# A change to a kernel

A Trainium2 kernel in raw Bass. Each change is traced through the code before it is run; then its result is given, and at the end why.

## The inputs

The reference program's inputs, by name, type and shape:

~~~text
x: float32 [16, 256, 512]
ctx_1024: float32 [16, 256, 512]
L0_attn_ln_gamma: float32 [512]
L0_attn_ln_beta: float32 [512]
L0_attn_Wq: float32 [512, 512]
L0_attn_bq: float32 [512]
L0_attn_Wk: float32 [512, 512]
L0_attn_bk: float32 [512]
L0_attn_Wv: float32 [512, 512]
L0_attn_bv: float32 [512]
L0_attn_Wo: float32 [512, 512]
L0_attn_bo: float32 [512]
L0_xattn_Wq: float32 [512, 1024]
L0_xattn_Wk: float32 [512, 1024]
L0_xattn_Wv: float32 [512, 1024]
L0_xattn_Wo: float32 [1024, 512]
L0_ffn_Wr: float32 [512, 8]
L0_ffn_W1: float32 [8, 512, 2048]
L0_ffn_b1: float32 [8, 2048]
L0_ffn_W2: float32 [8, 2048, 512]
L0_ffn_b2: float32 [8, 512]
~~~

## The kernel

This version passes the check below. Parts that the changes do not touch are left out, as marked.

~~~python
from contextlib import ExitStack
import concourse.bass as bass
from concourse import mybir
P = 128
F32 = mybir.dt.float32
F32R = mybir.dt.float32r
BF16 = mybir.dt.bfloat16
I32 = mybir.dt.int32
ALU = mybir.AluOpType
ACT = mybir.ActivationFunctionType
AX = mybir.AxisListType
EPS = 1e-5
MASKED = -1e30
B, L, D = 16, 256, 512
T = L // P
KT = D // P
HEADS = 16
# ... lines 18 to 20 left out
def fp(ap):
    return ap.bitcast(F32)
# ... lines 23 to 33 left out
def stand(eng, sem, value, stood):
    eng.wait_ge(sem, value)
    eng.sem_inc(stood, 1)
D1 = D // HEADS
# ... lines 38 to 57 left out
    return sum(n for n, by in map(spare_uses, steps) if by in released_by)
# ... lines 59 to 66 left out
        bank, before = self.n % 2, self.past[self.n]
# ... lines 68 to 71 left out
def self_attention(nc, x, gamma, beta, weights, biases, rope, x1, ahead):
    with ExitStack() as ctx:
        def sb(name, shape, dt=F32):
            return ctx.enter_context(nc.sbuf_tensor(name, shape, dt))
        def sem(name):
            return ctx.enter_context(nc.semaphore(name))
        def banks(name, n):
            return [ctx.enter_context(nc.psum_tensor(f"{name}{i}", [P, 512], F32)) for i in range(n)]
        halves = [[sb(f"a_w{e}{i}", [P, KT, D], F32R) for e in "hl"] for i in range(4)]
        wh, wl = [w[0] for w in halves], [w[1] for w in halves]
        bias = [sb(f"a_bias{i}", [P, D]) for i in range(4)]
        ident = sb("a_ident", [P, P])
        identb = sb("a_identb", [P, P], BF16)
        causal = sb("a_causal", [P, P], BF16)
        tables = sb("a_rope", [P, 2, 2, T, D1])
# ... lines 87 to 92 stand in the diff
            scaled = [sctx.enter_context(nc.sbuf_tensor(f"a_scaled{i}", [P, KT, D], F32)) for i in range(3)]
            gcol = sctx.enter_context(nc.sbuf_tensor("a_gcol", [P, KT], F32))
# ... lines 95 to 100 stand in the diff
            w_hi = sctx.enter_context(nc.semaphore("a_w_hi"))
            rep_ready = sctx.enter_context(nc.semaphore("a_rep_ready"))
            bw_ready = sctx.enter_context(nc.semaphore("a_bw_ready"))
            block = sctx.enter_context(nc.Block())
# ... lines 105 to 118 stand in the diff
                pool.memset(identb[:, :], 0.0).then_inc(made, 1)
                pool.memset(causal[:, :], 0.0).then_inc(made, 1)
                pool.memset(half[:, :], -0.5)
                pool.memset(acc[:, :, :], 0.0)
                pool.memset(o[:, :, :], 0.0)
                pool.wait_ge(made, 3)
                pool.affine_select(ident[:, :], ident[:, :], [[-1, P]], ALU.not_equal, 1.0, base=0, channel_multiplier=1)
                pool.affine_select(identb[:, :], identb[:, :], [[-1, P]], ALU.not_equal, 1.0, base=0, channel_multiplier=1)
# ... lines 127 to 148 stand in the diff
                    act.wait_ge(w_in[i], 16)
                    if i < 3:
                        act.wait_ge(w_scaled, i + 1)
                    act.activation(wh[i][:, :, :], (raw[i] if i == 3 else scaled[i])[:, :, :], ACT.Copy).then_inc(w_hi, 1)
            @block.tensor
            def _(pe):
                pe.wait_ge(rep_ready, 1)
                for i in range(3):
                    pe.wait_ge(w_in[i], 16)
                    bank = (F_ps[0], F_ps[1], S_ps[0])[i]
# ... lines 159 to 165 stand in the diff
        turned = [sb(f"a_turned{i}", [P, D]) for i in range(2)]
        stack = [[sb(f"a_stack{i}{t}", [P, HEADS, 4, D1], F32R) for t in range(T)] for i in range(2)]
        stackT = [sb(f"a_stackT{i}", [P, HEADS, L], F32R) for i in range(2)]
        v = [sb(f"a_v{t}", [P, HEADS, 2, D1], F32R) for t in range(T)]
        vfull = [sb(f"a_vfull{t}", [P, D]) for t in range(T)]
        negmax = sb("a_negmax", [P, 2, 4])
        probs = [sb(f"a_probs{i}", [P, 512]) for i in range(2)]
        sums = sb("a_sums", [P, T, HEADS])
        pTh = [sb(f"a_pTh{i}", [P, 4, P], F32R) for i in range(2)]
        pTl = [sb(f"a_pTl{i}", [P, 4, P], F32R) for i in range(2)]
        rsum = sb("a_rsum", [P, T, 4])
        osum = sb("a_osum", [P, T, 4, D1])
        oTh = [sb(f"a_oTh{t}", [P, KT, P], F32R) for t in range(T)]
        oTl = [sb(f"a_oTl{t}", [P, KT, P], F32R) for t in range(T)]
        bn = sb("a_bn", [P, 2, T, 6])
# ... lines 181 to 191 stand in the diff
                                for by in (("dve", "act"), ("dve",), ("act",))))
        def spare_first():
            return SpareBanks(0, 0, 0)
        def spare_last():
            return spare(B - 1, LAST1)
        def wait_spare(eng, before, first):
            by, count = before
            if not (first and isinstance(count, int) and count <= 0):
                eng.wait_ge(s["f_" + by], count)
# ... lines 201 to 208 stand in the diff
                sp.dma_start(x1[b + 1].rearrange("(t p) d -> p t d", p=P), acc[:, :, :]).then_inc(s["out_done"], 16)
            def load_acc(b):
# ... lines 211 to 217 stand in the diff
                store(b - 1)
                load_acc(b)
            load_xs(B - 1, spare(B - 2, to_nz).ready)
            for b in (B - 2, B - 1):
                store(b - 1)
                load_acc(b)
            sp.wait_ge(s["f_ready"], spare(B - 1).ready)
            for destination, source, arrived in ahead:
                sp.dma_start(destination, source).then_inc(arrived, 16)
            store(B - 1)
            sp.wait_ge(s["out_done"], 16 * (B + 1))
        @block.gpsimd
        def _(pool):
            pool.sem_inc(s["turned_ready"], 2)
            pool.sem_inc(s["base_ready"], 1)
            def rsqrt(own, which, ready):
                pool.tensor_scalar(ve[:, which, :], mv[:, which, :, 1], EPS, None, ALU.add).then_inc(s["own_pool"], 1)
                pool.wait_ge(s["own_pool"], own.next())
                pool.tensor_tensor(rstd[:, which, :], ve[:, which, :], half[:, :], ALU.pow).then_inc(ready, 1)
            def turn(own, by_dve, n, i):
# ... lines 238 to 242 left out
                pool.wait_ge(s["f_dve"], by_dve)
                pool.wait_ge(s["turned_ready"], n + 1)
                pool.tensor_tensor(turn_cos[:, :].rearrange("p (h d) -> p h d", h=HEADS),
                                   biased[i % 2][:, :].rearrange("p (h d) -> p h d", h=HEADS), cos, ALU.mult)
                for e in range(2):
                    last = pool.tensor_tensor(sn[:, :, :, e], b4[:, :, :, 1 - e],
                                              sin[:, :, e].unsqueeze(1).to_broadcast([P, HEADS, D1 // 2]), ALU.mult)
                last.then_inc(s["own_pool"], 1)
                pool.wait_ge(s["turned_lo"], n)
                pool.wait_ge(s["own_pool"], own.next())
                pool.tensor_tensor(turned[i % 2][:, :], turn_cos[:, :], turn_sin[:, :], ALU.add).then_inc(s["turned_ready"], 1)
            def body(b, order, ring, own):
                for step in order:
# ... lines 256 to 258 left out
                    if step[0] == "nstat":
                        stand(pool, s["stat"], b + step[1] + 1, s["stood"])
                        rsqrt(own, 0, s["rstd_ready"])
# ... lines 262 to 264 left out
                    elif step[0] == "pstat":
                        stand(pool, s["stat2"], b + 1, s["stood"])
                        rsqrt(own, 1, s["rstd2_ready"])
                    elif step[0] == "base":
                        pool.wait_ge(s["acc_in"], 16 * (b + 1))
                        pool.tensor_tensor(acc[:, :, :], acc[:, :, :], bias[3][:, :].unsqueeze(1).to_broadcast([P, T, D]),
                                           ALU.add).then_inc(s["base_ready"], 1)
# ... lines 272 to 278 left out
        def _(act):
            act.sem_inc(s["exp_done"], 2)
            def body(b, order, ring):
                u0 = NU1 * b
                for step in order:
                    n, by = spare_uses(step)
                    uses = [ring.next(by) for _ in range(n)]
                    if step[0] == "S":
                        u = step[1]
                        t, heads, g = UNITS1[u]
                        act.wait_ge(s["max_ready"], u0 + u + 1)
                        act.wait_ge(s["t_ready"], u0 + u + 1)
                        nj = P * (t + 1)
                        for j, h in enumerate(heads):
                            last = act.activation(probs[u % 2][:, j * nj:(j + 1) * nj], S_ps[u % 2][:, j * nj:(j + 1) * nj],
                                                  ACT.Exp, bias=negmax[:, u % 2, j:j + 1], accum_out=sums[:, t, h:h + 1])
                        last.then_inc(s["exp_done"], 1)
                    elif step[0] == "T":
                        u = step[1]
                        act.wait_ge(s["t_ready"], u0 + u + 3)
                        act.wait_ge(s["pv_done"], u0 + u + 1)
                        act.activation(pTh[u % 2][:, :, :], T_ps[u % 2][:, :], ACT.Copy).then_inc(s["p_hi"], 1)
                    elif step[0] == "nz":
                        for j, (bank, ready, _) in enumerate(uses):
                            act.wait_ge(s["f_ready"], ready)
                            act.activation(zh[:, 2 * j:2 * j + 2, :], F_ps[bank][:, :], ACT.Copy).then_inc(s["z_hi"], 1)
                    elif step[0] == "nstack":
                        i = step[1]
                        w, t = i % 2, i // 2
                        act.wait_ge(s["turned_ready"], 4 * (b + 1) + i + 3)
                        places = stack[w][t][:, :, 0:2, :] if w == 0 else stack[w][t][:, :, 0:4:2, :]
                        act.activation(places, turned[i % 2][:, :].rearrange("p (h d) -> p h d", h=HEADS).unsqueeze(2)
                                       .to_broadcast([P, HEADS, 2, D1]), ACT.Copy).then_inc(s["turned_hi"], 1)
                    elif step[0] == "nturn":
                        g, w = step[1:]
                        for t, (bank, ready, _) in enumerate(uses if w == 0 else []):
                            act.wait_ge(s["f_ready"], ready)
                            act.activation(stackT[w][:, 4 * g:4 * g + 4, t * P:(t + 1) * P], F_ps[bank][:, :]
                                           .rearrange("p (h q) -> p h q", h=4), ACT.Copy).then_inc(s["f_act"], 1)
                    elif step == ("nval", 0):
                        filled = ring.made["dve"]
                    elif step[0] in ("split", "nsplit"):
                        t = step[1]
                        act.wait_ge(s["pv_done"], NU1 * (b + (step[0] == "nsplit")) + 2)
                        act.wait_ge(s["f_dve"], filled if t == 0 else spare(b).made["dve"] - after(ORDER1, ("nval", 1)))
                        act.activation(v[t][:, :, 0, :], vfull[t][:, :].rearrange("p (h d) -> p h d", h=HEADS), ACT.Copy).then_inc(s["v_hi"], 1)
                    elif step[0] == "pot":
                        t = step[1]
                        bank, ready, _ = uses[0]
                        act.wait_ge(s["f_ready"], ready)
                        act.activation(oTh[t][:, :, :], F_ps[bank][:, :], ACT.Copy).then_inc(s["ot_hi"], 1)
# ... lines 330 to 335 left out
        def _(dve):
            dve.sem_inc(s["turned_lo"], 2)
            dve.sem_inc(s["v_lo"], 2)
            dve.sem_inc(s["p_lo"], 2)
            dve.sem_inc(s["o_ready"], 2)
            def own_step(own, last):
                last.then_inc(s["own_dve"], 1)
                stand(dve, s["own_dve"], own.next(), s["stood"])
            def outputs(b, g, own):
                dve.wait_ge(s["pv_done"], NU1 * b + 3 * g + 3 + 2)
                dve.wait_ge(s["o_ready"], 4 * b + g + 2)
# ... lines 347 to 349 left out
                dve.tensor_tensor(o[:, :, 4 * D1 * g:4 * D1 * (g + 1)].rearrange("p t (h d) -> p t h d", h=4), osum[:, :, :, :],
                                  rsum[:, :, :].unsqueeze(3).to_broadcast([P, T, 4, D1]), ALU.mult).then_inc(s["o_ready"], 1)
            def body(b, order, ring, own):
                u0 = NU1 * b
                for step in order:
# ... lines 355 to 366 left out
                        dve.tensor_tensor(pTl[u % 2][:, :, :], T_ps[u % 2][:, :].rearrange("p (a q) -> p a q", a=4), fp(pTh[u % 2][:, :, :]), ALU.subtract).then_inc(s["p_lo"], 1)
# ... lines 368 to 378 left out
                    elif step[0] in ("nnorm", "pnorm"):
                        which, rows, n, done = (0, xs, b + step[1] + 1, "z_ready") if step[0] == "nnorm" else (1, acc, b + 1, "out_ready")
# ... lines 381 to 395 left out
                        dve.tensor_tensor(biased[i % 2][:, :], F_ps[bank][:, :], bias[i % 2][:, :], ALU.add).then_inc(s["f_dve"], 1)
# ... lines 397 to 403 left out
                        dve.tensor_tensor(vfull[t][:, :], F_ps[bank][:, :], bias[2][:, :], ALU.add).then_inc(s["f_dve"], 1)
# ... lines 405 to 413 left out
                        dve.tensor_tensor(oTl[t][:, :, :], F_ps[bank][:, :].rearrange("p (a q) -> p a q", a=KT), fp(oTh[t][:, :, :]), ALU.subtract).then_inc(s["f_dve"], 1)
# ... lines 415 to 419 left out
                        dve.scalar_tensor_tensor(acc[:, t, :], acc[:, t, :], 2.0, F_ps[bank][:, :], ALU.mult, ALU.add).then_inc(s["f_dve"], 1)
# ... lines 421 to 434 left out
            def turned_lo(b, i):
# ... lines 436 to 447 left out
        def _(pe):
            pe.sem_inc(s["t_ready"], 2)
            pe.sem_inc(s["pv_done"], 2)
            def body(b, order, ring, first):
                u0 = NU1 * b
                split = {}
                for step in order:
                    n, by = spare_uses(step)
                    uses = [ring.next(by) for _ in range(n)]
                    if step[0] == "S":
# ... lines 458 to 460 left out
                        pe.wait_ge(s["exp_done"], u0 + u + 1)
                        if u == 0:
                            pe.wait_ge(s["f_act"], spare(b).made["act"])
                            pe.wait_ge(s["f_dve"], spare(b).made["dve"] - after(ORDER1, ("nturn", 3, 1)))
# ... lines 465 to 467 left out
                        pe.matmul(S_ps[u % 2][:, :].rearrange("p (h j) -> p h j", j=nj)[:, :, nj - P:nj], identb[:, :],
                                  causal[:, :].unsqueeze(1).to_broadcast([P, len(heads), P]), start=False, stop=True).then_inc(s["s_ready"], 1)
                    elif step[0] == "T":
                        u = step[1]
                        pe.wait_ge(s["exp_done"], u0 + u + 3)
                        pe.wait_ge(s["p_lo"], u0 + u + 1)
                        for a in range(4):
                            last = pe.transpose(T_ps[u % 2][:, a * P:(a + 1) * P], probs[u % 2][:, a * P:(a + 1) * P], ident[:, :])
                        last.then_inc(s["t_ready"], 1)
                    elif step[0] == "V":
                        u = step[1]
                        t, heads, g = UNITS1[u]
                        pe.wait_ge(s["p_lo"], u0 + u + 3)
                        if u < T:
                            pe.wait_ge(s["v_lo"], 2 * b + u + 1 + 2)
                        if u % 3 == 0:
                            pe.wait_ge(s["o_ready"], 4 * b + g + 1)
# ... lines 485 to 490 left out
                        last.then_inc(s["pv_done"], 1)
                    elif step[0] == "nz":
                        pe.wait_ge(s["z_ready"], b + 2)
                        for j, (bank, _, before) in enumerate(uses):
                            wait_spare(pe, before, first)
                            for a in range(2):
                                for t in range(T):
                                    k = 2 * j + a
                                    last = pe.transpose(F_ps[bank][:, a * L + t * P:a * L + (t + 1) * P],
                                                        xs[:, t, k * P:(k + 1) * P], ident[:, :])
                            last.then_inc(s["f_ready"], 1)
                    elif step[0] == "nproj" or step[0] == "nval":
# ... lines 503 to 506 left out
                        if step == ("nproj", 0):
                            pe.wait_ge(s["f_dve"], ring.made["dve"] - 1)
                        for k in range(KT):
                            last = product3(pe, F_ps[bank][:, :], (zh[:, k, t * P:(t + 1) * P], zl[:, k, t * P:(t + 1) * P]),
                                            (wh[w][:, k, :], wl[w][:, k, :]), k == 0, k == KT - 1)
                        last.then_inc(s["f_ready"], 1)
                    elif step[0] == "nturn":
                        g, w = step[1:]
                        if (g, w) == (0, 0):
                            pe.wait_ge(s["turned_lo"], 4 * (b + 2) + 2)
                        for t, (bank, _, before) in enumerate(uses):
                            wait_spare(pe, before, first)
                            for a in range(4):
                                last = pe.transpose(F_ps[bank][:, a * P:(a + 1) * P], fp(stack[w][t][:, 4 * g + a, :, :]), ident[:, :])
                            last.then_inc(s["f_ready"], 1)
                    elif step[0] == "pot":
# ... lines 523 to 526 left out
                        pe.wait_ge(s["o_ready"], 4 * b + 2)
                        for k in range(KT):
                            last = pe.transpose(F_ps[bank][:, k * P:(k + 1) * P], o[:, t, k * P:(k + 1) * P], ident[:, :])
                        last.then_inc(s["f_ready"], 1)
                    elif step[0] == "py":
# ... lines 532 to 534 left out
                        pe.wait_ge(s["f_dve"], split[t])
                        for k in range(KT):
                            last = product3(pe, F_ps[bank][:, :], (oTh[t][:, k, :], oTl[t][:, k, :]),
                                            (wh[3][:, k, :], wl[3][:, k, :]), k == 0, k == KT - 1)
                        last.then_inc(s["f_ready"], 1)
# ... lines 540 to 546 left out
PAIRS = HEADS // 2
WINDOW = 128
ORDER2 = []
for _m in range(PAIRS - 1):
# ... lines 551 to 561 left out
def cross_attention(nc, x1, context, weights, x2, x2T, pooled_out, raw, w_in):
    with ExitStack() as ctx:
        def sb(name, shape, dt=F32):
            return ctx.enter_context(nc.sbuf_tensor(name, shape, dt))
        def sem(name):
            return ctx.enter_context(nc.semaphore(name))
        def banks(name, n):
            return [ctx.enter_context(nc.psum_tensor(f"{name}{i}", [P, 512], F32)) for i in range(n)]
        xs = sb("c_xs", [P, 2, T, D])
# ... lines 571 to 575 left out
        rows = [KT, KT, KT, PAIRS]
        cols = [EMBED, EMBED, EMBED, D]
        wh = [sb(f"c_wh{i}", [P, rows[i], cols[i]], F32R) for i in range(4)]
        wl = [sb(f"c_wl{i}", [P, rows[i], cols[i]], F32R) for i in range(4)]
# ... lines 580 to 582 left out
        half = sb("c_half", [P, T])
        pooled = sb("c_pooled", [P, KT, B + 1])
        qh = [sb(f"c_qh{i}", [P, 2, L], F32R) for i in range(2)]
        ql = [sb(f"c_ql{i}", [P, 2, L], F32R) for i in range(2)]
        kh = [sb(f"c_kh{i}", [P, L], F32R) for i in range(2)]
        kl = [sb(f"c_kl{i}", [P, L], F32R) for i in range(2)]
        acc = sb("c_acc", [P, T, D])
# ... lines 590 to 605 stand in the diff
                    last = pool.memset(m[:, :], 0.0)
                last.then_inc(made, 1)
                pool.memset(half[:, :], -0.5)
                for m in (acc[:, :, :], mv[:, :, :], rstd[:, :]):
                    pool.memset(m, 0.0)
                for i in range(2):
                    pool.memset(fp(qh[i][:, :, :]), 0.0)
                    pool.memset(fp(ql[i][:, :, :]), 0.0)
                pool.wait_ge(made, 1)
                for m in (ident, identb):
# ... lines 616 to 632 stand in the diff
        pTl = [sb(f"c_pTl{i}", [P, 4, P], F32R) for i in range(2)]
        rsum = sb("c_rsum", [P, T, 2])
        o = sb("c_o", [P, T, 2, D2])
        oTh = [sb(f"c_oTh{i}", [P, L], F32R) for i in range(2)]
# ... lines 637 to 646 stand in the diff
        def turn_banks(b):
            return SpareBanks(24 * b, 24 * b + 2, 0)
        def turn_uses(kind):
# ... lines 650 to 668 stand in the diff
                sp.dma_start(acc[:, :, :], rows_of(x1, b + 1)).then_inc(s["acc_in"], 16)
            def store(b):
                sp.wait_ge(s["out_ready"], b + 2)
                sp.dma_start(rows_of(x2, b + 1), acc[:, :, :]).then_inc(s["out_done"], 16)
            def store_transposed(b):
# ... lines 674 to 680 stand in the diff
            batch(B - 1, False)
            store(B - 1)
            store_transposed(B)
            sp.wait_ge(s["s_dve"], 8 + 10 * (B - 1) + 4)
            sp.dma_start(pooled_out, pooled[:, :, :]).then_inc(s["pooled_done"], 16)
            sp.wait_ge(s["pooled_done"], 16)
            sp.wait_ge(s["out_done"], 16 * (B + 1))
            sp.wait_ge(s["outT_done"], 16 * (B + 2))
        @block.gpsimd
        def _(pool):
            pool.sem_inc(s["rstd_ready"], 1)
            with pool.Fori(0, B) as b:
                stand(pool, s["stat"], b + 1, s["stood"])
                pool.tensor_scalar(ve[:, :], mv[:, :, 1], EPS, None, ALU.add).then_inc(s["own_pool"], 1)
                pool.wait_ge(s["own_pool"], b + 1)
                pool.tensor_tensor(rstd[:, :], ve[:, :], half[:, :], ALU.pow).then_inc(s["rstd_ready"], 1)
        @block.scalar
        def _(act):
            act.sem_inc(s["exp_done"], 2)
            def body(b, order, ring, turns, first):
                for kind, i in order:
# ... lines 702 to 704 left out
                    if kind == "S":
                        act.wait_ge(s["max_ready"], 16 * b + i + 1)
                        for j in range(2):
                            last = act.activation(probs[i % 2][:, j, :], S_ps[uses[0][0]][:, j * L:(j + 1) * L], ACT.Exp,
                                                  bias=negmax[:, i % 2, j:j + 1], accum_out=sums[:, i % 2, i - i % 2 + j:i - i % 2 + j + 1])
                        last.then_inc(s["exp_done"], 1)
                    elif kind in ("T", "ot"):
                        bank, ready, _ = uses[0]
                        act.wait_ge(s["t_ready"], ready)
                        to, n = (pTh[i % 2][:, :, :], 512) if kind == "T" else (oTh[i % 2][:, :], L)
                        act.activation(to, T_ps[bank][:, 0:n], ACT.Copy).then_inc(s["t_hi"], 1)
                    elif kind in ("prj", "nprj"):
                        act.wait_ge(s["f_ready"], project_count(b, kind, i))
                        for j in range(2):
                            h = slice(j * D2, (j + 1) * D2)
                            act.activation(qh[i % 2][h, j, :], F_ps[h, 0:L], ACT.Copy, scale=D2 ** -0.5)
                        act.activation(kh[i % 2][:, :], F_ps[:, L:2 * L], ACT.Copy).then_inc(s["f_hi"], 1)
                    elif kind == "nx":
                        bank, ready, _ = uses[0]
                        act.wait_ge(s["s_ready"], ready)
                        act.activation(inTh[:, i // 2, 2 * (i % 2):2 * (i % 2) + 2, :], S_ps[bank][:, :], ACT.Copy).then_inc(s["n_hi"], 1)
                    elif kind == "nv":
                        bank, ready, _ = uses[0]
                        act.wait_ge(s["s_ready"], ready)
                        if not first:
                            act.wait_ge(s["pv_done"], PAIRS * (b + 1))
                        act.activation(v[i // 2][:, 8 * (i % 2):8 * (i % 2) + 8, 0, :], S_ps[bank][:, :]
                                       .rearrange("p (h d) -> p h d", h=8), ACT.Copy).then_inc(s["n_hi"], 1)
                    elif kind in ("xt", "lxt"):
                        bank, ready, _ = uses[0]
                        act.wait_ge(s["outT_done"], 16 * (b + (kind == "lxt") + 1))
                        act.wait_ge(s["s_ready"], ready)
                        act.activation(outT[:, 2 * i:2 * i + 2, :], S_ps[bank][:, :], ACT.Copy).then_inc(s["outT_ready"], 1)
# ... lines 738 to 742 left out
        def _(dve):
            dve.sem_inc(s["t_dve"], 2)
            dve.sem_inc(s["f_dve"], 1)
            dve.sem_inc(s["o_ready"], 1)
            dve.sem_inc(s["y_dve"], 1)
            def outputs(b, m, own):
                dve.wait_ge(s["pv_done"], PAIRS * b + m + 1)
                dve.wait_ge(s["o_ready"], PAIRS * b + m + 1)
                dve.reciprocal(rsum[:, :, :], sums[:, :, 2 * m:2 * m + 2])
                dve.tensor_reduce(o[:, :, :, :].rearrange("p t h d -> p (t h) d"), O_ps[:, :]
                                  .rearrange("p (g e d) -> p g d e", e=2, d=D2), AX.X, ALU.add).then_inc(s["own_dve"], 1)
                stand(dve, s["own_dve"], own.next(), s["stood"])
                dve.tensor_tensor(o[:, :, :, :], o[:, :, :, :], rsum[:, :, :].unsqueeze(3).to_broadcast([P, T, 2, D2]),
                                  ALU.mult).then_inc(s["o_ready"], 1)
            def body(b, order, ring, turns, own):
                for kind, i in order:
# ... lines 759 to 761 left out
                    if kind == "S":
                        bank, ready, _ = uses[0]
                        dve.wait_ge(s["s_ready"], ready)
                        dve.wait_ge(s["exp_done"], 16 * b + i + 1)
                        dve.tensor_reduce(negmax[:, i % 2, :], S_ps[bank][:, :].rearrange("p (h j) -> p h j", h=2),
                                          AX.X, ALU.max, negate=True).then_inc(s["max_ready"], 1)
                    elif kind in ("T", "ot"):
                        bank, ready, _ = uses[0]
                        dve.wait_ge(s["t_hi"], ready)
                        if kind == "T":
                            dve.tensor_tensor(pTl[i % 2][:, :, :], T_ps[bank][:, :].rearrange("p (a q) -> p a q", a=4),
                                              fp(pTh[i % 2][:, :, :]), ALU.subtract).then_inc(s["t_dve"], 1)
                        else:
                            dve.tensor_tensor(oTl[i % 2][:, :], T_ps[bank][:, 0:L], fp(oTh[i % 2][:, :]), ALU.subtract).then_inc(s["t_dve"], 1)
# ... lines 776 to 778 left out
                    elif kind in ("prj", "nprj"):
                        dve.wait_ge(s["f_hi"], project_count(b, kind, i))
                        for j in range(2):
                            h = slice(j * D2, (j + 1) * D2)
                            dve.scalar_tensor_tensor(ql[i % 2][h, j, :], F_ps[h, 0:L], D2 ** -0.5, fp(qh[i % 2][h, j, :]),
                                                     ALU.mult, ALU.subtract)
                        dve.tensor_tensor(kl[i % 2][:, :], F_ps[:, L:2 * L], fp(kh[i % 2][:, :]), ALU.subtract).then_inc(s["f_dve"], 1)
                    elif kind == "nx":
                        bank, _, _ = uses[0]
                        half_of = (slice(None), i // 2, slice(2 * (i % 2), 2 * (i % 2) + 2))
                        dve.wait_ge(s["n_hi"], 8 * (b + 1) + i + 1)
                        dve.tensor_tensor(inTl[half_of], S_ps[bank][:, :].rearrange("p (a q) -> p a q", a=2), fp(inTh[half_of]),
                                          ALU.subtract).then_inc(s["s_dve"], 1)
                    elif kind == "nv":
                        bank, _, _ = uses[0]
                        dve.wait_ge(s["n_hi"], 8 * (b + 1) + 4 + i + 1)
                        h = slice(8 * (i % 2), 8 * (i % 2) + 8)
                        dve.tensor_tensor(v[i // 2][:, h, 1, :], S_ps[bank][:, :].rearrange("p (h d) -> p h d", h=8),
                                          fp(v[i // 2][:, h, 0, :]), ALU.subtract).then_inc(s["s_dve"], 1)
                    elif kind in ("xt", "lxt"):
                        bank, _, _ = uses[0]
                        entry = b + (kind == "lxt")
                        dve.wait_ge(s["outT_ready"], 2 * entry + i + 1)
                        dve.tensor_reduce(pooled[:, 2 * i:2 * i + 2, entry], S_ps[bank][:, :].rearrange("p (a q) -> p a q", a=2),
                                          AX.X, ALU.add).then_inc(s["s_dve"], 1)
                    elif kind in ("norm", "lnorm"):
# ... lines 805 to 807 left out
                        last.then_inc(s["out_ready"], 1)
                    elif (kind, i) == ("y", PAIRS - 1):
                        dve.wait_ge(s["acc_in"], 16 * (b + 1))
                        dve.wait_ge(s["y_ready"], b + 1)
                        for t in range(T):
                            last = dve.tensor_tensor(acc[:, t, :], Y_ps[t][:, :], acc[:, t, :], ALU.add)
                        last.then_inc(s["y_dve"], 1)
                        dve.wait_ge(s["y_dve"], b + 2)
# ... lines 816 to 930 left out
FC = 4
FT = FF // P // FC
RING = 4
# ... lines 934 to 940 left out
def route(nc, pooled_in, wr, banks, table, etab, btab, newtab):
    with ExitStack() as ctx:
        def sb(name, shape, dt=F32):
            return ctx.enter_context(nc.sbuf_tensor("r_" + name, shape, dt))
# ... lines 945 to 1033 left out
def experts(nc, x2, x2T, pooled_in, wr, w1, b1, w2, b2, out):
    with ExitStack() as ctx:
        def sb(name, shape, dt=F32):
            return ctx.enter_context(nc.sbuf_tensor("e_" + name, shape, dt))
        def sem(name):
            return ctx.enter_context(nc.semaphore("e_" + name))
        def banks(name, n):
            return [ctx.enter_context(nc.psum_tensor(f"e_{name}{i}", [P, 512], F32)) for i in range(n)]
# ... lines 1042 to 1071 left out
        raw = [sb(f"raw{i}", [P, 4, 512]) for i in range(RING)]
        wh = {"w1": [sb(f"w1h{c}", [P, KT, 512], F32R) for c in range(FC)], "w2": [sb(f"w2h{c}", [P, FT, D], F32R) for c in range(FC)]}
        wl = {"w1": [sb(f"w1l{c}", [P, KT, 512], F32R) for c in range(FC)], "w2": [sb(f"w2l{c}", [P, FT, D], F32R) for c in range(FC)]}
# ... lines 1075 to 1089 left out
        w_in = [sem(f"w_in{i}") for i in range(RING)]
# ... lines 1091 to 1152 left out
                pool.sem_inc(s["stood"], 1)
# ... lines 1154 to 1164 left out
                pool.tensor_scalar(ve[:, :], mv[:, :, 1], EPS, None, ALU.add).then_inc(s["own_pool"], 1)
                pool.wait_ge(s["own_pool"], 2 * n + 1)
                pool.tensor_tensor(rstd[:, :], ve[:, :], half[:, :], ALU.pow).then_inc(s["own_pool"], 1)
# ... lines 1168 to 1183 left out
        def _(act):
# ... lines 1185 to 1190 left out
            def hidden(n, c):
                if c == 0:
                    act.wait_ge(s["b1_ready"], n + 1)
                for j in range(2):
# ... lines 1195 to 1197 left out
                    for a in range(2):
                        last = act.activation(hf[j][:, a, :], H_ps[2 * (c % 2) + j][:, a * L:(a + 1) * L], ACT.Gelu,
                                              bias=b1cur[:, FT * c + 2 * j + a:FT * c + 2 * j + a + 1])
# ... lines 1201 to 1207 left out
                act.sem_inc(s["w_hi"], 1)
# ... lines 1209 to 1215 left out
            def body(n, order, new):
                for kind, i in order:
# ... lines 1218 to 1228 left out
                    elif kind == "nx":
# ... lines 1230 to 1232 left out
                        act.activation(xh[:, :, :], xraw[:, :, :], ACT.Copy).then_inc(s["x_hi"], 1)
# ... lines 1234 to 1239 left out
        def _(dve):
            dve.sem_inc(s["w_lo"], RING)
            dve.sem_inc(s["x_lo"], 1)
            dve.sem_inc(s["h_lo"], 2)
            dve.sem_inc(s["base_ready"], 1)
            dve.sem_inc(s["y_read"], 1)
            def split(n, chunk):
                kind, c = chunk
                k = CHUNKS.index(chunk)
                dve.wait_ge(s["w_hi"], chunk_no(n, chunk) + 1)
                dve.tensor_tensor(wl[kind][c][:, :, :], raw[k % RING][:, :, :], fp(wh[kind][c][:, :, :]), ALU.subtract).then_inc(s["w_lo"], 1)
            def hidden(n, c):
                for j in range(2):
                    g = 2 * (FC * n + c) + j
                    dve.wait_ge(s["h_hi"], g + 1)
                    dve.tensor_tensor(hl[c % 2][:, 2 * j:2 * j + 2, :], hf[j][:, :, :], fp(hh[c % 2][:, 2 * j:2 * j + 2, :]),
                                      ALU.subtract).then_inc(s["h_lo"], 1)
            def in_place(n, chunk):
                dve.wait_ge(s["w_lo"], chunk_no(n, chunk) + RING)
                dve.sem_inc(s["w_lo"], 1)
# ... lines 1260 to 1264 left out
            def body(n, order, new):
                for kind, i in order:
# ... lines 1267 to 1274 left out
                    elif kind == "nx":
                        dve.wait_ge(s["x_hi"], n + 2)
                        dve.tensor_tensor(xl[:, :, :], xraw[:, :, :], fp(xh[:, :, :]), ALU.subtract).then_inc(s["x_lo"], 1)
                    elif kind == "base":
                        dve.wait_ge(s["acc_in"], 16 * (n + 1))
                        dve.wait_ge(s["b2_in"], 16 * (n + 1))
                        dve.wait_ge(s["weight_ready"], n + 1)
                        for t in range(T):
                            last = dve.scalar_tensor_tensor(acc[:, t, :], b2cur[:, :], wcur[:, 0:1], acc[:, t, :], ALU.mult, ALU.add)
                        last.then_inc(s["base_ready"], 1)
                    elif kind == "end":
                        dve.wait_ge(s["base_ready"], n + 2)
                        dve.wait_ge(s["y_done"], FC * (n + 1))
                        for t in range(T):
                            last = dve.scalar_tensor_tensor(acc[:, t, :], Y_ps[t][:, :], wcur[:, 0:1], acc[:, t, :], ALU.mult, ALU.add)
# ... lines 1290 to 1293 left out
                        last.then_inc(s["own_dve"], 1)
                        stand(dve, s["own_dve"], n + 1, s["stood"])
                        for t in range(T):
                            last = dve.bn_aggr(mv[:, t, :], bn[:, t, :])
                        last.then_inc(s["stat"], 1)
# ... lines 1299 to 1304 left out
        def _(pe):
            def hidden(n, c):
                pe.wait_ge(s["w_lo"], chunk_no(n, ("w1", c)) + RING + 1)
                if c == 0:
                    pe.wait_ge(s["x_lo"], n + 2)
                for j in range(2):
                    g = 2 * (FC * n + c) + j
                    pe.wait_ge(s["gelu_done"], g + 1)
                    for a in range(2):
                        f = slice((2 * j + a) * P, (2 * j + a + 1) * P)
                        for k in range(KT):
                            last = product3(pe, H_ps[2 * (c % 2) + j][:, a * L:(a + 1) * L], (wh["w1"][c][:, k, f], wl["w1"][c][:, k, f]),
                                            (xh[:, k, :], xl[:, k, :]), k == 0, k == KT - 1)
                    last.then_inc(s["h_ready"], 1)
            def result(n, c):
                pe.wait_ge(s["w_lo"], chunk_no(n, ("w2", c)) + RING + 1)
# ... lines 1321 to 1323 left out
                for a in range(FT):
                    for t in range(T):
                        q = slice(t * P, (t + 1) * P)
                        last = product3(pe, Y_ps[t][:, :], (hh[c % 2][:, a, q], hl[c % 2][:, a, q]), (wh["w2"][c][:, a, :], wl["w2"][c][:, a, :]),
# ... lines 1328 to 1351 left out
NAMES = (["x", "ctx_1024"] + ["L0_attn_" + n for n in ATTN] + ["L0_xattn_W" + c for c in "qkvo"]
         + ["L0_ffn_" + n for n in ("Wr", "W1", "b1", "W2", "b2")])
def decoder_layer(nc, a, out):
    x1 = nc.dram_tensor("x1", (B + 1, L, D), F32).ap()
    x2 = nc.dram_tensor("x2", (B + 1, L, D), F32).ap()
    x2T = nc.dram_tensor("x2T", (B + 1, P, KT, L), F32).ap()
    pooled = nc.dram_tensor("pooled", (P, KT, B + 1), F32).ap()
# ... lines 1359 to 1365 stand in the diff
        self_attention(nc, a["x"], a["L0_attn_ln_gamma"], a["L0_attn_ln_beta"], [a["L0_attn_W" + c] for c in "qkvo"],
                       [a["L0_attn_b" + c] for c in "qkvo"], a["rope"], x1, ahead)
        cross_attention(nc, x1, a["ctx_1024"], cross_weights, x2, x2T, pooled, raw, w_in)
    experts(nc, x2, x2T, pooled, a["L0_ffn_Wr"], a["L0_ffn_W1"], a["L0_ffn_b1"], a["L0_ffn_W2"], a["L0_ffn_b2"], out)
def kernel(**inputs):
    import numpy as _np
# ... lines 1372 to 1382 left out
    out = nc.dram_tensor("out_0_dram", (B, L, D), F32, kind="ExternalOutput").ap()
# ... lines 1384 to 1386 left out
~~~

## The check

Each version is built for the chip and then run in the instruction-level simulator with its race detector on. The run must end, and the outputs must be finite and agree with the reference within bounds. A version can fail by a data race, a semaphore race, a deadlock, NaN or inf, wrong values, a read of memory that it has not written, or a refusal by the build. The simulator fills memory that was never written with NaN and refuses most reads of bytes that still belong to an earlier tile. The race detector takes semaphore waits and drains, with what follows from them, as order. Queue order serves between TensorE's matmuls and transposes, except in the row-tile case below; on another engine it does not order a compute instruction's write after an earlier compute instruction's read, whatever the distance. It also counts as data races, when nothing orders them, two engines on one PSUM bank and 32-partition quadrant, reads included; two matmuls from different row tiles of one tiling mode into one bank and quadrant; and two Pool instructions in which different Q7 cores both read or both write the same 16 partitions, the cores being counted from each operand's start partition. A wait on an engine's compute instruction covers its earlier compute instructions. Most reads of SBUF or PSUM bytes last written under another tensor's name are refused, padding included.

## Change 1, to the kernel above

~~~diff
--- before.py
+++ after.py
@@ -87,6 +87,12 @@
         half = sb("a_half", [P, T])
         acc = sb("a_acc", [P, T, D])
         o = sb("a_o", [P, T, D])
+        xs = sb("a_xs", [P, T, D])
+        names = ["xs_in", "acc_in", "out_done", "stat", "rstd_ready", "z_ready", "f_ready", "f_dve", "f_act", "z_hi",
+                 "turned_ready", "turned_hi", "turned_lo", "v_hi", "v_lo",
+                 "s_ready", "max_ready", "exp_done", "t_ready", "p_hi", "p_lo", "pv_done", "o_ready",
+                 "ot_hi", "base_ready", "stat2", "rstd2_ready", "out_ready", "own_dve", "own_pool", "stood"]
+        s = {n: sem("a_" + n) for n in names}
         S_ps, T_ps, O_ps, F_ps = banks("a_S", 2), banks("a_T", 2), banks("a_O", 2), banks("a_F", 2)
         with ExitStack() as sctx:
             raw = [sctx.enter_context(nc.sbuf_tensor(f"a_raw{i}", [P, KT, D], F32)) for i in range(4)]
@@ -95,6 +101,7 @@
             bcol = sctx.enter_context(nc.sbuf_tensor("a_bcol", [P, KT], F32))
             brep = sctx.enter_context(nc.sbuf_tensor("a_brep", [P, KT, P], F32))
             w_in = [sctx.enter_context(nc.semaphore(f"a_w_in{i}")) for i in range(4)]
+            cols_in = sctx.enter_context(nc.semaphore("a_cols_in"))
             small_in = sctx.enter_context(nc.semaphore("a_small_in"))
             made = sctx.enter_context(nc.semaphore("a_made"))
             w_scaled = sctx.enter_context(nc.semaphore("a_w_scaled"))
@@ -105,14 +112,15 @@
             @block.sync
             def _(sp):
                 with nc.allow_non_contiguous_dma("gamma and beta as columns, once"):
-                    sp.dma_start(gcol[:, :], gamma.rearrange("(t p) -> p t", p=P)).then_inc(small_in, 16)
-                    sp.dma_start(bcol[:, :], beta.rearrange("(t p) -> p t", p=P)).then_inc(small_in, 16)
+                    sp.dma_start(gcol[:, :], gamma.rearrange("(t p) -> p t", p=P)).then_inc(cols_in, 16)
+                    sp.dma_start(bcol[:, :], beta.rearrange("(t p) -> p t", p=P)).then_inc(cols_in, 16)
                 for i in range(4):
                     sp.dma_start(raw[i][:, :, :], weights[i].rearrange("(t p) n -> p t n", p=P)).then_inc(w_in[i], 16)
                 for i in range(4):
                     sp.dma_start(bias[i][:, :], biases[i].partition_broadcast(P)).then_inc(small_in, 16)
                 sp.dma_start(tables[:, :, :, :, :], rope).then_inc(small_in, 16)
-                sp.wait_ge(small_in, 16 * 7)
+                sp.dma_start(xs[:, :, :], x[0].rearrange("(t p) d -> p t d", p=P)).then_inc(s["xs_in"], 16)
+                sp.wait_ge(small_in, 16 * 5)
             @block.gpsimd
             def _(pool):
                 pool.memset(ident[:, :], 0.0).then_inc(made, 1)
@@ -127,22 +135,26 @@
                 pool.affine_select(causal[:, :], causal[:, :], [[-1, P]], ALU.is_ge, MASKED, base=0, channel_multiplier=1)
             @block.vector
             def _(dve):
-                dve.wait_ge(small_in, 16 * 7)
+                dve.wait_ge(cols_in, 32)
                 dve.tensor_copy(brep[:, :, :], bcol[:, :].unsqueeze(2).to_broadcast([P, KT, P])).then_inc(rep_ready, 1)
+                def scale(i):
+                    dve.wait_ge(w_in[i], 16)
+                    for t in range(KT):
+                        last = dve.tensor_scalar(scaled[i][:, t, :], raw[i][:, t, :], gcol[:, t:t + 1], None, ALU.mult)
+                    last.then_inc(w_scaled, 1)
+                scale(0)
                 for i in range(4):
-                    full = raw[i] if i == 3 else scaled[i]
-                    dve.wait_ge(w_in[i], 16)
-                    if i < 3:
-                        for t in range(KT):
-                            last = dve.tensor_scalar(full[:, t, :], raw[i][:, t, :], gcol[:, t:t + 1], None, ALU.mult)
-                        last.then_inc(w_scaled, 1)
+                    if i < 2:
+                        scale(i + 1)
+                    if i == 3:
+                        dve.wait_ge(w_in[3], 16)
                     dve.wait_ge(w_hi, i + 1)
-                    dve.tensor_tensor(wl[i][:, :, :], full[:, :, :], fp(wh[i][:, :, :]), ALU.subtract)
-                    if i == 3:
-                        dve.tensor_scalar(bias[3][:, :], bias[3][:, :], 0.5, None, ALU.mult)
-                    if i < 3:
-                        dve.wait_ge(bw_ready, i + 1)
-                        dve.tensor_tensor(bias[i][:, :], (F_ps[0], F_ps[1], S_ps[0])[i][:, :], bias[i][:, :], ALU.add)
+                    dve.tensor_tensor(wl[i][:, :, :], (raw[3] if i == 3 else scaled[i])[:, :, :], fp(wh[i][:, :, :]), ALU.subtract)
+                dve.wait_ge(small_in, 16 * 5)
+                for i in range(3):
+                    dve.wait_ge(bw_ready, i + 1)
+                    dve.tensor_tensor(bias[i][:, :], (F_ps[0], F_ps[1], S_ps[0])[i][:, :], bias[i][:, :], ALU.add)
+                dve.tensor_scalar(bias[3][:, :], bias[3][:, :], 0.5, None, ALU.mult)
             @block.scalar
             def _(act):
                 for i in range(4):
@@ -159,7 +171,6 @@
                     for t in range(KT):
                         last = pe.matmul(bank[:, :], brep[:, t, :], raw[i][:, t, :], start=t == 0, stop=t == KT - 1)
                     last.then_inc(bw_ready, 1)
-        xs = sb("a_xs", [P, T, D])
         zh, zl = sb("a_zh", [P, KT, L], F32R), sb("a_zl", [P, KT, L], F32R)
         biased = [sb(f"a_biased{i}", [P, D]) for i in range(2)]
         turn_cos, turn_sin = sb("a_turn_cos", [P, D]), sb("a_turn_sin", [P, D])
@@ -181,11 +192,6 @@
         mv = sb("a_mv", [P, 2, T, 2])
         ve = sb("a_ve", [P, 2, T])
         rstd = sb("a_rstd", [P, 2, T])
-        names = ["xs_in", "acc_in", "out_done", "stat", "rstd_ready", "z_ready", "f_ready", "f_dve", "f_act", "z_hi",
-                 "turned_ready", "turned_hi", "turned_lo", "v_hi", "v_lo",
-                 "s_ready", "max_ready", "exp_done", "t_ready", "p_hi", "p_lo", "pv_done", "o_ready",
-                 "ot_hi", "base_ready", "stat2", "rstd2_ready", "out_ready", "own_dve", "own_pool", "stood"]
-        s = {n: sem("a_" + n) for n in names}
         block = ctx.enter_context(nc.Block())
         def spare(b, order=()):
             return SpareBanks(*(uses_in(FIRST1, *by) + uses_in(ORDER1, *by) * b + uses_in(order, *by)
@@ -201,8 +207,7 @@
         @block.sync
         def _(sp):
             def load_xs(b, transposed):
-                if transposed is not None:
-                    sp.wait_ge(s["f_ready"], transposed)
+                sp.wait_ge(s["f_ready"], transposed)
                 sp.dma_start(xs[:, :, :], x[b].rearrange("(t p) d -> p t d", p=P)).then_inc(s["xs_in"], 16)
             def store(b):
                 sp.wait_ge(s["out_ready"], b + 2)
@@ -211,7 +216,6 @@
                 sp.wait_ge(s["out_done"], 16 * (b + 1))
                 sp.dma_start(acc[:, :, :], x[b].rearrange("(t p) d -> p t d", p=P)).then_inc(s["acc_in"], 16)
             to_nz = ORDER1[:ORDER1.index(("nz",)) + 1]
-            load_xs(0, None)
             load_xs(1, T)
             with sp.Fori(0, B - 2) as b:
                 load_xs(b + 2, spare(b, to_nz).ready)
@@ -590,16 +594,37 @@
         mv = sb("c_mv", [P, T, 2])
         rstd = sb("c_rstd", [P, T])
         S_ps, T_ps, F_ps, O_ps, Y_ps = banks("c_S", 2), banks("c_T", 2), banks("c_F", 1)[0], banks("c_O", 1)[0], banks("c_Y", 2)
+        names = ["xs_in", "acc_in", "out_done", "outT_done", "pooled_done", "s_ready", "s_dve", "exp_done", "max_ready", "n_hi",
+                 "t_ready", "t_hi", "t_dve", "f_ready", "f_hi", "f_dve", "pv_done", "o_ready", "y_ready", "y_dve",
+                 "stat", "rstd_ready", "out_ready", "outT_ready", "own_dve", "own_pool", "stood"]
+        s = {n: sem("c_" + n) for n in names}
+        def rows_of(tensor, b):
+            return tensor[b].rearrange("(t p) d -> p t d", p=P)
+        def load_inputs(sp, b):
+            sp.dma_start(xs[:, 0, :, :], rows_of(x1, b + 1)).then_inc(s["xs_in"], 16)
+            sp.dma_start(xs[:, 1, :, :], rows_of(context, b)).then_inc(s["xs_in"], 16)
         with ExitStack() as sctx:
-            unsplit = [raw[:, i % 3, :].rearrange("p (t n) -> p t n", t=rows[i]) for i in range(4)]
+            raw_o = sctx.enter_context(nc.sbuf_tensor("c_raw_o", [P, PAIRS // 2, D], F32))
+            pieces = [(i, slice(0, KT), raw[:, i, :].rearrange("p (t n) -> p t n", t=KT)) for i in range(3)]
+            pieces += [(3, slice(0, PAIRS // 2), raw_o[:, :, :]),
+                       (3, slice(PAIRS // 2, PAIRS), raw[:, 0, PAIRS // 2 * D:].rearrange("p (t n) -> p t n", n=D))]
             made = sctx.enter_context(nc.semaphore("c_made"))
             w_hi = sctx.enter_context(nc.semaphore("c_w_hi"))
             w_lo = sctx.enter_context(nc.semaphore("c_w_lo"))
             block = sctx.enter_context(nc.Block())
+            def low(eng, n):
+                i, tiles, where = pieces[n]
+                eng.wait_ge(w_hi, n + 1)
+                return eng.tensor_tensor(wl[i][:, tiles, :], where, fp(wh[i][:, tiles, :]), ALU.subtract)
             @block.sync
             def _(sp):
+                def load_wo(n):
+                    _, tiles, where = pieces[n]
+                    sp.dma_start(where, weights[3].rearrange("(t p) n -> p t n", p=P)[:, tiles, :]).then_inc(w_in[n], 16)
+                load_wo(3)
                 sp.wait_ge(w_lo, 1)
-                sp.dma_start(unsplit[3], weights[3].rearrange("(t p) n -> p t n", p=P)).then_inc(w_in[3], 16)
+                load_wo(4)
+                load_inputs(sp, 0)
             @block.gpsimd
             def _(pool):
                 for m in (ident, identb, far[0], far[1]):
@@ -616,17 +641,18 @@
                     pool.affine_select(m[:, :], m[:, :], [[-1, P]], ALU.not_equal, 1.0, base=0, channel_multiplier=1)
                 pool.affine_select(far[0][:, :], far[0][:, :], [[-1, P]], ALU.is_ge, MASKED, base=0, channel_multiplier=1)
                 pool.affine_select(far[1][:, :], far[1][:, :], [[1, P]], ALU.is_ge, MASKED, base=0, channel_multiplier=-1)
+                pool.wait_ge(w_in[1], 16)
+                low(pool, 1)
             @block.vector
             def _(dve):
-                for i in range(4):
-                    dve.wait_ge(w_in[i], 16)
-                    dve.wait_ge(w_hi, i + 1)
-                    dve.tensor_tensor(wl[i][:, :, :], unsplit[i], fp(wh[i][:, :, :]), ALU.subtract).then_inc(w_lo, 1)
+                for n in (0, 2, 3, 4):
+                    dve.wait_ge(w_in[n], 16)
+                    low(dve, n).then_inc(w_lo, 1)
             @block.scalar
             def _(act):
-                for i in range(4):
-                    act.wait_ge(w_in[i], 16)
-                    act.activation(wh[i][:, :, :], unsplit[i], ACT.Copy).then_inc(w_hi, 1)
+                for n, (i, tiles, where) in enumerate(pieces):
+                    act.wait_ge(w_in[n], 16)
+                    act.activation(wh[i][:, tiles, :], where, ACT.Copy).then_inc(w_hi, 1)
         negmax = sb("c_negmax", [P, 2, 2])
         sums = sb("c_sums", [P, T, HEADS])
         pTh = [sb(f"c_pTh{i}", [P, 4, P], F32R) for i in range(2)]
@@ -637,10 +663,6 @@
         oTl = [sb(f"c_oTl{i}", [P, L], F32R) for i in range(2)]
         bn = sb("c_bn", [P, T, 6])
         ve = sb("c_ve", [P, T])
-        names = ["xs_in", "acc_in", "out_done", "outT_done", "pooled_done", "s_ready", "s_dve", "exp_done", "max_ready", "n_hi",
-                 "t_ready", "t_hi", "t_dve", "f_ready", "f_hi", "f_dve", "pv_done", "o_ready", "y_ready", "y_dve",
-                 "stat", "rstd_ready", "out_ready", "outT_ready", "own_dve", "own_pool", "stood"]
-        s = {n: sem("c_" + n) for n in names}
         block = ctx.enter_context(nc.Block())
         def score_banks(b):
             return SpareBanks(8 + 26 * b, 8 + 10 * b, 2 + 16 * b)
@@ -650,19 +672,13 @@
             return 1 if kind in ("T", "ot") else 0
         def project_count(b, kind, m):
             return PAIRS * (b + (kind == "nprj")) + m + 1
-        def rows_of(tensor, b):
-            return tensor[b].rearrange("(t p) d -> p t d", p=P)
         @block.sync
         def _(sp):
             sp.sem_inc(s["outT_done"], 16)
-            def load_inputs(b, transposed):
-                if transposed is not None:
-                    sp.wait_ge(s["s_ready"], transposed)
-                sp.dma_start(xs[:, 0, :, :], rows_of(x1, b + 1)).then_inc(s["xs_in"], 16)
-                sp.dma_start(xs[:, 1, :, :], rows_of(context, b)).then_inc(s["xs_in"], 16)
             def batch(b, more):
                 if more:
-                    load_inputs(b + 1, 4 if isinstance(b, int) else 8 + 26 * (b - 1) + to_nx)
+                    sp.wait_ge(s["s_ready"], 4 if isinstance(b, int) else 8 + 26 * (b - 1) + to_nx)
+                    load_inputs(sp, b + 1)
                 store(b - 1)
                 store_transposed(b)
                 sp.wait_ge(s["out_done"], 16 * (b + 1))
@@ -674,7 +690,6 @@
                 sp.wait_ge(s["outT_ready"], 2 * b + 2)
                 sp.dma_start(x2T[b], outT[:, :, :]).then_inc(s["outT_done"], 16)
             to_nx = sum(score_uses(kind)[0] for kind, _ in ORDER2[:ORDER2.index(("nx", 3)) + 1])
-            load_inputs(0, None)
             batch(0, True)
             with sp.Fori(1, B - 1) as b:
                 batch(b, True)
@@ -1359,7 +1374,7 @@
     with nc.sbuf_tensor("c_raw", [P, 3, KT * EMBED], F32) as raw:
         pass
     with ExitStack() as ctx:
-        w_in = [ctx.enter_context(nc.semaphore(f"c_w_in{i}")) for i in range(4)]
+        w_in = [ctx.enter_context(nc.semaphore(f"c_w_in{i}")) for i in range(5)]
         cross_weights = [a["L0_xattn_W" + c] for c in "qkvo"]
         ahead = [(raw[:, i, :].rearrange("p (t n) -> p t n", t=KT), cross_weights[i].rearrange("(t p) n -> p t n", p=P), w_in[i])
                  for i in range(3)]
~~~

### Trace

1. Hunks in order.
- Self setup: `xs` and the semaphore dict `s` are allocated before the scoped setup tensors.
- `cols_in` is new, and gamma and beta move onto it. `small_in` now counts 5, and the `xs` load of row 0 is issued in setup.
- The DVE setup is reordered: `scale(i)` runs one ahead, and the bias adds come last.
- The old `xs` and `names` allocations go, `load_xs(0, None)` goes, and `load_xs` always waits.
- Cross: `names`/`s`, `rows_of` and `load_inputs` move up. `raw_o` is new, and five `pieces` replace `unsplit`.
- SP loads Wo in two halves and then xs. Pool takes low half 1; DVE takes 0, 2, 3, 4; ACT takes all five.
- Cross main block: `load_inputs(0, None)` goes. `w_in` grows to 5.

2. `cols_in`. The two DMAs add 32 and the only wait is `dve.wait_ge(cols_in, 32)`, the full sum, so no partial arrival can satisfy it. It stands ahead of the `brep` copy (reads `bcol`) and of every `scale` (reads `gcol`). No other printed line reads either tensor.

3. `small_in`. Four bias loads and `tables` make 5 DMAs, 80 in all. SP and DVE both wait for 80, and DVE does so before the first touch of `bias[i]`. The semaphore is released only after the block, when all five have arrived.

4. DVE order in setup. The sequence is scale(0), scale(1), wait w_hi 1, low 0, scale(2), wait w_hi 2, low 1, wait w_hi 3, low 2, then w_in[3], w_hi 4, low 3.
Could it lock? ACT trip 0 needs w_in[0] and w_scaled 1, which scale(0) gives before DVE waits. Trip 1 needs w_scaled 2, given before w_hi 1 is awaited. Trip 2 needs w_scaled 3, given by scale(2) ahead of the w_hi 2 wait. Trip 3 needs only the load. There is no cycle.

5. Does low i read `scaled[i]` safely, being DVE's own output? The VectorE page of the Trainium skill says the drain does not make a same-engine read after write safe. Here the path is w_scaled i+1 to ACT, then `w_hi` i+1 back to DVE before the subtract. The increment on the last of the four tensor_scalars covers the earlier ones, and that wait settles it for i = 0, 1, 2. For i = 3 the source is `raw[3]`, under `w_in[3]`.

6. The bias adds read F_ps[0], F_ps[1] and S_ps[0] after bw_ready 1, 2 and 3. PE needs only rep_ready and w_in, so it never waits on DVE's later work. While DVE reads F_ps[0], PE may write F_ps[1] or S_ps[0]: other banks. Each bank is written once in setup. PE reads `raw[i]`, which nobody rewrites. `bias[3]` is halved once and is touched by nothing else there.

7. Early `xs` load in self. `xs` is [P, 2, 512] fp32, 4 KiB, and lies below the scoped tensors. It is held by the outer ctx, so later tensors cannot take its bytes while the DMA is in flight. Pool's printed memsets go to ident, identb, causal, half, acc and o. `xs_in` rises by 16 once for row 0, as before, and its semaphore is in the outer ctx too. Next comes `load_xs(1, T)`, which waits f_ready 2: the transposes of row 0. With `load_xs(0, None)` gone, the load count stays B, and no remaining caller passes None.
Setup space: 64 KiB of split weights, 8 of bias, about 2 of tables and identities, acc, o and xs 12, raw 32, scaled 24, brep 2. That is about 144 KiB, far below 208.

8. Cross: where does `c_raw` lie? It is allocated and released at the base before ctx, so cross tensors start on the same bytes. Each plane of `raw` is KT*EMBED floats. With EMBED 1024 (the `sums`/heads geometry gives 16 heads of 64) that is 4096 floats, 16 KiB. `xs = sb("c_xs", [P, 2, T, D])` is the first allocation: 2*2*512*4 = 8192 bytes, exactly raw[:, 0, 0:2048]. So loading xs in setup overwrites the first half of plane 0. Is that half finished with?

9. Readers of plane 0 in its first state: ACT n=0 (w_hi 1) and DVE n=0, whose `low` waits w_hi 1 and then increments w_lo. SP has `sp.wait_ge(w_lo, 1)` before `load_wo(4)` and `load_inputs(sp, 0)`. The only source of w_lo is DVE, n=0 first; Pool's low has no increment. So value 1 means both readings are complete, ACT's through DVE's wait.

10. Piece 4 lives at `raw[:, 0, PAIRS // 2 * D:]`. 8 // 2 * 512 = 2048, so it is bytes 8192 to 16383 and starts where c_xs ends. The xs DMAs and the piece 4 DMA are unordered with each other, but disjoint. Reads of piece 4 happen under `w_in[4]`, whose bytes were last written under c_raw. Planes 1 and 2 stay under c_raw and untouched: 16384 onward is clear of c_xs. The name rule is therefore met; had piece 4 sat in the lower half, it would have been broken.

11. Shapes. Piece 4: 2048 floats as t=4, n=512. Destination `wh[3][:, 4:8, :]` of [P, 8, 512]: match. Piece 3: `raw_o` [P, 4, 512] against 0:4. The DRAM side (t p) n with t=8 is sliced by the same tiles. Every row of wh[3] and wl[3] is written. Pieces 0-2 are [P, 4, 1024].

12. Semaphore counts. ACT raises w_hi to 5 in piece order. DVE waits 1, 3, 4, 5 and Pool waits 2. w_in[0..2] come from `ahead`, each 16. w_in[3] comes before any SP wait. w_in[4] needs w_lo 1, which needs only piece 0. ACT blocked at n=4 has already given w_hi 4. There is no cycle.

13. Pool's `low(pool, 1)` is a tensor_tensor subtract: SBUF inputs raw plane 1 and fp(wh[1]), output F32R wl[1] in SBUF. GpSimd has no PSUM access, and none is used. All operands start at partition 0, so each core stays in its own 16 partitions, apart from its affine_select neighbours' buffers. The DVE sharing of ports costs only time. Would Pool accept an F32R output? The Trainium skill does not say; DVE does the same operation with it. Completion has no increment, but the reader of wl[1] is in the next Block, as is the reader of the final affine_selects, which carry no printed increment either. The block's end is not printed, so this keeps a small doubt.

14. `raw_o` space. First region 48 KiB (the unprinted lines 571-575 are not itemised, so this part is uncertain), weights 128, qh/ql/kh/kl 12, acc 4, small about 2. Adding 8 stays below what the main phase adds in the same place: pTh and pTl 8, oTh and oTl 4, o 1 and more. So the old peak dominates. Those later tensors overwrite raw_o's bytes only after ACT and DVE finish the block.

15. `load_inputs(sp, 0)` reads x1[1]. Self's SP ended with out_done 16*(B+1), so that store has landed. xs_in gains 32 as before. `batch(0, True)` waits s_ready 4 before reloading, the former value; in the loop the expression is unchanged. Closures `rows_of`, `s` and `x1` exist before use. Semaphores number a few dozen, below the 256 on the core, of which some are reserved.

16. Weighing. No fault was found. The riskiest new access is the c_xs DMA over live c_raw bytes; it is closed by `sp.wait_ge(w_lo, 1)` together with the 2048-float offset of piece 4. What remains is Pool writing F32R and the unprinted block end. The forecast is a pass.

Verdict before the run: it passes the check (chance of passing: 86 in 100).

### Result

The version passed the check.

## Why change 1 passed

A near version failed with a semaphore race:

~~~text
SemaphoreRace: SP (I-2319) increments semaphore 103:c_w_in3 from 16 to 32 and is not ordered after Activation (I-2375)'s wait for it >= 16, which can be met by SP (I-2317) (incremented it to 16) and also by this update: on hardware the wait may pass after either.
~~~

From that version to this one:

~~~diff
--- before.py
+++ after.py
@@ -609,5 +609,4 @@
             pieces += [(3, slice(0, PAIRS // 2), raw_o[:, :, :]),
                        (3, slice(PAIRS // 2, PAIRS), raw[:, 0, PAIRS // 2 * D:].rearrange("p (t n) -> p t n", n=D))]
-            arrived = [16, 16, 16, 16, 32]
             made = sctx.enter_context(nc.semaphore("c_made"))
             w_hi = sctx.enter_context(nc.semaphore("c_w_hi"))
@@ -620,10 +619,10 @@
             @block.sync
             def _(sp):
-                def load_wo(piece):
-                    _, tiles, where = piece
-                    sp.dma_start(where, weights[3].rearrange("(t p) n -> p t n", p=P)[:, tiles, :]).then_inc(w_in[3], 16)
-                load_wo(pieces[3])
+                def load_wo(n):
+                    _, tiles, where = pieces[n]
+                    sp.dma_start(where, weights[3].rearrange("(t p) n -> p t n", p=P)[:, tiles, :]).then_inc(w_in[n], 16)
+                load_wo(3)
                 sp.wait_ge(w_lo, 1)
-                load_wo(pieces[4])
+                load_wo(4)
                 load_inputs(sp, 0)
             @block.gpsimd
@@ -648,10 +647,10 @@
             def _(dve):
                 for n in (0, 2, 3, 4):
-                    dve.wait_ge(w_in[pieces[n][0]], arrived[n])
+                    dve.wait_ge(w_in[n], 16)
                     low(dve, n).then_inc(w_lo, 1)
             @block.scalar
             def _(act):
                 for n, (i, tiles, where) in enumerate(pieces):
-                    act.wait_ge(w_in[i], arrived[n])
+                    act.wait_ge(w_in[n], 16)
                     act.activation(wh[i][:, tiles, :], where, ACT.Copy).then_inc(w_hi, 1)
         negmax = sb("c_negmax", [P, 2, 2])
@@ -1376,5 +1375,5 @@
         pass
     with ExitStack() as ctx:
-        w_in = [ctx.enter_context(nc.semaphore(f"c_w_in{i}")) for i in range(4)]
+        w_in = [ctx.enter_context(nc.semaphore(f"c_w_in{i}")) for i in range(5)]
         cross_weights = [a["L0_xattn_W" + c] for c in "qkvo"]
         ahead = [(raw[:, i, :].rearrange("p (t n) -> p t n", t=KT), cross_weights[i].rearrange("(t p) n -> p t n", p=P), w_in[i])
~~~

The place that could most easily break is the output weight, now loaded in two pieces: piece 3 into `raw_o`, piece 4 into the upper half of raw plane 0. The deciding line is `.then_inc(w_in[n], 16)`, with `range(5)` semaphores, so each piece's `wait_ge(w_in[n], 16)` has exactly one DMA that can meet it.

The near version put both pieces on `w_in[3]` and waited for 16, then 32. SP's only wait between the two loads is `sp.wait_ge(w_lo, 1)`. DVE's n = 0 gives that, and it needs only w_in[0] and w_hi 1, so it says nothing about ACT's later wait for piece 3, nor about the arrival of the first load. The second load could therefore raise c_w_in3 from 16 to 32 before or after ACT's wait for 16, which is what the message reports. It names I-2317 and I-2319, likely `load_wo(pieces[3])` and `load_wo(pieces[4])`.

The rule is the message's: a wait must not be satisfiable also by a later increment that is ordered neither after the wait nor after the increments that the wait counted. The DMA page gives the chip hazard: two DMAs in flight on one semaphore can fill the count before the first has landed.

The reuse of plane 0 is ordered too: w_lo 1 follows both readers of piece 0, and c_xs takes bytes 0 to 8191 while piece 4 takes 8192 to 16383.

The trace in hindsight. The forecast was right. Steps 9 and 10 settle the memory reuse, and their numbers recount: 2 * 2 * 512 * 4 = 8192 bytes, and 8 // 2 * 512 = 2048 floats. Step 12 sets down that `w_in[3]` and `w_in[4]` are separate, but tests them only for a cycle. It does not ask whether a second increment could meet ACT's wait, the risk that the near version met; step 2 looked at full sums only for `cols_in`. One count is false: step 7 says that the self-attention load count stays B, but the loads are row 0 in setup, `load_xs(1, T)`, B - 2 in the loop and a last `load_xs(B - 1, ...)`, which is B + 1, as before the change; the verdict does not rest on it. Step 14 rested partly on left-out lines 571 to 575, and step 13 on the unprinted block end. The pass settles, for the build and the simulator, the doubts about Pool's F32R output and the block end; on the chip, not run.

To carry over. When one load is split into pieces that are awaited separately, check that each piece has its own semaphore, or that the second DMA is issued only after every wait for the first or after the first has arrived in full; a wait on progress that itself follows neither does not give that order.
